# A change to a kernel

A Trainium2 kernel in raw Bass. Each change is traced through the code before it is run; then its result is given, and at the end why.

## The inputs

From the reference program:

~~~python
kernel_name = 'mk_sandwich_d1_jaxref_r8_91a45b'
~~~

The reference program's inputs, by name, type and shape:

~~~text
L0_attn_hidden_states: float32 [4, 512, 512]
L0_attn_q_codes: int32 [512, 4096]
L0_attn_q_scales: float32 [4, 4096]
L0_attn_k_codes: int32 [512, 1024]
L0_attn_k_scales: float32 [4, 1024]
L0_attn_v_codes: int32 [512, 1024]
L0_attn_v_scales: float32 [4, 1024]
L0_attn_o_codes: int32 [4096, 512]
L0_attn_o_scales: float32 [32, 512]
L0_ffn_gate_w: int32 [1376, 512]
L0_ffn_gate_s: float32 [1376]
L0_ffn_up_w: int32 [1376, 512]
L0_ffn_up_s: float32 [1376]
L0_ffn_down_w: int32 [512, 1376]
L0_ffn_down_s: float32 [512]
~~~

## The kernel

This version passes the check below. Parts that the changes do not touch are left out, as marked.

~~~python
from contextlib import ExitStack
import concourse.bass as bass
from concourse import mybir
F32 = mybir.dt.float32
F16 = mybir.dt.float16
I32 = mybir.dt.int32
ALU = mybir.AluOpType
ACT = mybir.ActivationFunctionType
AX = mybir.AxisListType.X
P = 128
NB, S, D = 4, 512, 512
NH, NKV, HD = 32, 8, 128
GS = 128
HG = NH // NKV
KT = D // P
TT = S // P
NT = NB * TT
UNITS = NKV * NB
QW, KW = HG * HD, HD
GW = QW + 2 * KW
DFF = 1376
FT = -(-DFF // P)
FLAST = DFF - (FT - 1) * P
EPS = 1e-5
X_UP = 16.0
W_UP = 1024.0
P_UP = 4096.0
O_UP = 16.0
H_DOWN = 1.0 / 16.0
QK_UP = 16.0
SCORE_SCALE = float(HD) ** -0.5 / (QK_UP * QK_UP)
MASKED = 32768.0
GROUPS = ((3,), (2,), (1, 0))
NG = len(GROUPS)
S_AT = {3: (0, 0), 2: (1, 0), 1: (2, 0), 0: (2, 256)}
T_AT = {3: (0, 0), 2: (1, 0), 1: (0, 0), 0: (0, 256)}
P_AT = {3: 0, 2: 512, 1: 896, 0: 1152}
PW = 1280
DONE = (1, 2, 4)
FULL = (("K",), ("V", "Q0"), ("Q1",), ("Q2", "Q3"))
LAST = (("Y0",), ("X0", "Y1"), ("X1", "Y2"), ("X2", "Y3"))
START = ("K", "V", "Q0", "Q1", "Q2", "Q3")
def sequence(slots):
    return tuple(x for pieces in slots for x in ("O0", "O1", "O2") + pieces + ("O3",))
def made(U, r, h, slots, back=0):
    if h < back:
        U, r, h, slots = U - 1, 1 - r, h + HG, FULL
    names, result = sequence(slots), []
    for piece in slots[h - back]:
        if piece[0] in "KVQ":
            at = names.index(piece)
            upto = [name for name in names[:at + 1] if name[0] in "KVQ"]
            result.append((U + 1, 1 - r, piece, at % 2, pieces_before(U) + len(upto),
                           act_before(U) + sum(map(act_takes, upto))))
    return result
def pieces_before(U):
    return len(START) * (U + 1)
def outs_before(U):
    return 16 * U - 4
def act_takes(piece):
    return 1 if piece == "V" else 2
def act_before(U):
    return 11 * (U + 1)
def rope_index(V, piece):
    return 5 * V + (0 if piece == "K" else 1 + int(piece[1]))
def after(eng, sem, value):
    if isinstance(value, int) and value <= 0:
        return
    eng.wait_ge(sem, value)
def flat(ap):
    return ap.rearrange("p a w -> p (a w)")
def layer(nc, x, w_codes, w_scales, o_codes, o_scales,
          gate_t, gate_s, up_t, up_s, down_t, down_s, cos_t, sin_t, ident_in, mask_in, out):
    ctx = ExitStack()
    with ctx:
        def sem(name):
            return ctx.enter_context(nc.semaphore(name))
        def psum(name, shape):
            return ctx.enter_context(nc.psum_tensor(name, shape, F32))
        def sb(name, shape, dt, where=ctx):
            return where.enter_context(nc.sbuf_tensor(name, shape, dt))
        ps_s = psum("ps_s", [P, 3, 512])
        ps_o = psum("ps_o", [P, 512])
        ps_t = psum("ps_t", [P, 2, 512])
        ps_p = psum("ps_p", [P, 2, 512])
        gu_bank = [ps_s[:, 0, :], ps_s[:, 1, :], ps_s[:, 2, :], ps_o[:, :]]
        y = sb("y", [P, NB, KT, S], F32)
        x_hi = sb("x_hi", [P, KT, NB * S], F16)
        x_lo = sb("x_lo", [P, KT, NB * S], F16)
        ffn_w = sb("ffn_w", [P, 2 * KT * DFF + FT * D], F16)
        gate_w = ffn_w[:, 0:KT * DFF].rearrange("p (k f) -> p k f", k=KT)
        up_w = ffn_w[:, KT * DFF:2 * KT * DFF].rearrange("p (k f) -> p k f", k=KT)
        down_w = ffn_w[:, 2 * KT * DFF:].rearrange("p (k d) -> p k d", k=FT)
        xs = ffn_w[:, 0:2 * NT * D].bitcast(F32).rearrange("p (t d) -> p t d", d=D)
        gate_f = sb("gate_f", [P, FT], F32)
        up_f = sb("up_f", [P, FT], F32)
        down_f = sb("down_f", [P, D], F32)
        ident = sb("ident", [P, P], F32)
        stats = sb("stats", [P, 4, 6], F32)
        mv = sb("mv", [P, 4, 2], F32)
        ve = sb("ve", [P, 4], F32)
        rstd = sb("rstd", [P, 4], F32)
        minus_half = sb("minus_half", [P, 4], F32)
        swap = sb("swap", [P, 2, S], F32)
        rot = sb("rot", [P, 2, S], F32)
# ... lines 106 to 161 left out
        xt_ps = sem("xt_ps")
        xt_hi = sem("xt_hi")
        xt_lo = sem("xt_lo")
        w_cent = sem("w_cent")
        w_prod = sem("w_prod")
        w_hid = sem("w_hid")
        w_lod = sem("w_lod")
        o_cent = sem("o_cent")
        piece_ps = sem("piece_ps")
# ... lines 171 to 209 left out
        def w_product(n):
            return prob[:, n % 2, 0:GW] if isinstance(n, int) and n < KT else w_val[:, :]
        block = ctx.enter_context(nc.Block())
        @block.sync
        def _(sp):
            def load_x(b):
                sp.dma_start(xs[:, b * TT:(b + 1) * TT, :],
                             x[b].rearrange("(t p) d -> p t d", p=P)).then_inc(x_in[b], 16)
            def load_w(n, buf):
                after(sp, w_prod, n - 1)
                sp.sem_inc(sp_passed)
                G, k = (n >> 2) & (NKV - 1), n & (KT - 1)
                sp.dma_start(w_code[:, buf, :],
                             w_codes[bass.ds(G, 1), bass.ds(k * P, P), :].rearrange("a p w -> p (a w)")
                             ).then_inc(w_in[buf], 16)
                sp.dma_start(w_scale[:, buf, :],
                             w_scales[bass.ds(G, 1), bass.ds(k, 1), :].rearrange("a k w -> (a k) w").to_broadcast([P, GW])
                             ).then_inc(w_in[buf], 16)
            def load_o(m, buf):
                after(sp, o_cent, m - 1)
                sp.sem_inc(sp_passed)
                H = m & (NH - 1)
                sp.dma_start(o_code[:, buf, :], o_codes[bass.ds(H * P, P), :]).then_inc(o_in[buf], 16)
            for i in range(TT):
                sp.dma_start(xs[:, i, :], x[0, i * P:(i + 1) * P, :]).then_inc(x0_in[i], 16)
            load_w(0, 0)
            sp.dma_start(ident[:, :], ident_in).then_inc(const_in, 16)
            load_w(1, 1)
            load_w(2, 0)
# ... lines 239 to 254 left out
            def unit(U, r):
                load_w(U + 6, r % 2)
                load_o(U + 5, (r + 1) % 2)
# ... lines 258 to 260 left out
            def load_res(t):
                after(sp, m_res, t - 1)
                sp.dma_start(xres[:, t % 2, :], x[t // TT, (t % TT) * P:(t % TT + 1) * P, :]).then_inc(res_in[t % 2], 16)
            sp.wait_ge(rot_sum, 5 * UNITS)
# ... lines 265 to 277 left out
        def _(pool):
            pool.memset(minus_half[:, :], -0.5).then_inc(half_set, 1)
            pool.wait_ge(half_set, 1)
            def rstd_batch(b):
                pool.wait_ge(ln_ve, b + 1)
                pool.tensor_tensor(rstd[:, :], ve[:, :], minus_half[:, :], ALU.pow).then_inc(ln_rstd, 1)
            def dequant_w(n, buf):
                pool.wait_ge(w_in[buf], 32 * ((n >> 1) + 1))
                after(pool, w_lod, n)
                pool.sem_inc(pool_passed)
                pool.tensor_scalar(w_val[:, :], w_code[:, buf, :], -8.0, 1.0, ALU.add, ALU.mult).then_inc(w_cent, 1)
                pool.wait_ge(w_cent, n - KT + 1)
                pool.tensor_tensor(w_val[:, :], w_val[:, :], w_scale[:, buf, :], ALU.mult).then_inc(w_prod, 1)
            def rotate(V, vpar, piece, acted, taken):
                buf = rope_index(vpar, piece) % 2
                pool.wait_ge(piece_act, acted)
                pool.tensor_tensor(swap[:, buf, :], swap[:, buf, :], sin[:, :], ALU.mult).then_inc(sin_done, 1)
                pool.wait_ge(piece_dve, taken)
                pool.wait_ge(sin_done, rope_index(V, piece) + 1)
                pool.tensor_tensor(rot[:, buf, :], rot[:, buf, :], swap[:, buf, :], ALU.add).then_inc(rot_sum, 1)
            def normalise(n, hp):
                pool.wait_ge(inv_done, n + 1)
                pool.sem_inc(pool_passed)
                for group in GROUPS:
                    for i in group:
                        a = P_AT[i]
                        t = prob[:, hp, a:a + (i + 1) * P]
                        pool.tensor_scalar(t, t, inv_sum[:, hp, i:i + 1], P_UP, ALU.mult, ALU.mult).then_inc(norm_done, 1)
            def start_piece(j):
                if START[j] != "V":
                    rotate(0, 0, START[j], sum(map(act_takes, START[:j + 1])), j + 1)
            for b in range(NB):
                pool.memset(y[:, b, :, :], 0.0).then_inc(y_zero, 1)
            rstd_batch(0)
            rstd_batch(1)
            pool.wait_ge(table_in, 64)
            start_piece(0)
            start_piece(1)
            rstd_batch(2)
            start_piece(2)
            start_piece(3)
            rstd_batch(3)
            start_piece(4)
            normalise(0, 0)
            start_piece(5)
            dequant_w(4, 0)
            def power(q):
                pool.wait_ge(m_ve, q + 1)
                pool.tensor_tensor(rstd[:, q % 4:q % 4 + 1], ve[:, q % 4:q % 4 + 1], minus_half[:, 0:1],
                                   ALU.pow).then_inc(m_rstd, 1)
            def unit(U, r, slots, last=False, first=False):
                for h in range(HG):
                    if not (first and h == 0):
                        for V, vpar, piece, bank, taken, acted in made(U, r, h, slots, 1):
                            if piece != "V":
                                rotate(V, vpar, piece, acted, taken)
                    if not (last and h == HG - 1):
                        normalise(U * HG + h + 1, (h + 1) % 2)
                    for piece in slots[h]:
                        if piece[0] == "Y":
                            power(2 * int(piece[1]))
                            power(2 * int(piece[1]) + 1)
                    if h == 1 and not last:
                        dequant_w(U + 5, (r + 1) % 2)
            unit(0, 0, FULL, first=True)
            unit(1, 1, FULL)
            pool.wait_ge(xt_lo, NT)
            pool.dma_start(gate_w[:, :, :], gate_t.rearrange("(k p) f -> p k f", p=P)).then_inc(ffn_in, 16)
            pool.dma_start(up_w[:, :, :], up_t.rearrange("(k p) f -> p k f", p=P)).then_inc(ffn_in, 16)
# ... lines 347 to 352 left out
            unit(UNITS - 2, 0, FULL)
            unit(UNITS - 1, 1, LAST, last=True)
            for q in range(2 * TT, 3 * NT):
                power(q)
        @block.scalar
        def _(act):
            def w_high(n):
                act.wait_ge(w_prod, n + 1)
                act.activation(flat(w_hi[:, bass.ds(n & (2 * KT - 1), 1), :]), w_product(n), ACT.Copy,
                               scale=W_UP).then_inc(w_hid, 1)
            def o_centre(m, buf):
                act.wait_ge(o_in[buf], 16 * ((m >> 1) + 1))
                act.activation(flat(wo[:, bass.ds(m & (2 * HG - 1), 1), :]), o_code[:, buf, :], ACT.Copy,
                               bias=-8.0).then_inc(o_cent, 1)
            def xt_high(b):
                for t in range(b * TT, (b + 1) * TT):
                    act.wait_ge(xt_ps, t + 1)
                    act.activation(x_hi[:, :, t * P:(t + 1) * P],
                                   ps_t[:, t % 2, :].rearrange("p (k c) -> p k c", k=KT),
                                   ACT.Copy, scale=X_UP).then_inc(xt_hi, 1)
            def rope_high(V, vpar, piece):
                buf = rope_index(vpar, piece) % 2
                if piece == "K":
                    dst = k_hi[:, vpar, :]
                    after(act, s_ps, (V - 1) * HG * NG)
                else:
                    dst = q_hi[:, int(piece[1]), :]
                    after(act, s_ps, ((V - 1) * HG + int(piece[1]) + 1) * NG)
                act.wait_ge(rot_sum, rope_index(V, piece) + 1)
                act.activation(dst, rot[:, buf, :], ACT.Copy).then_inc(rot_hi, 1)
            def take(V, vpar, piece, bank, n):
                act.wait_ge(piece_ps, n + 1)
                if piece == "V":
                    after(act, ot_ps, (V - 1) * HG)
                    act.activation(v_hi[:, vpar, :], ps_p[:, bank, :], ACT.Copy,
                                   scale=1.0 / (X_UP * W_UP)).then_inc(piece_act, 1)
                else:
                    buf = rope_index(vpar, piece) % 2
                    after(act, rot_sum, rope_index(V, piece) - 1)
                    act.activation(swap[0:64, buf, :], ps_p[64:128, bank, :], ACT.Copy).then_inc(piece_act, 1)
                    act.activation(swap[64:128, buf, :], ps_p[0:64, bank, :], ACT.Copy).then_inc(piece_act, 1)
            def start_piece(j):
                take(0, 0, START[j], j % 2, j)
                if j and START[j - 1] != "V":
                    rope_high(0, 0, START[j - 1])
            def exps(n, hp):
                act.wait_ge(bias_done, n + 1)
                after(act, t_ps, (n - 1) * NG)
                for group in GROUPS:
                    for i in group:
                        bank, col = S_AT[i]
                        w = (i + 1) * P
                        act.activation(prob[:, hp, P_AT[i]:P_AT[i] + w], ps_s[:, bank, col:col + w], ACT.Exp,
                                       bias=exp_bias[:, hp, i:i + 1], scale=SCORE_SCALE,
                                       accum_out=exp_sum[:, hp, i:i + 1]).then_inc(exp_done, 1)
            def pt_high(n, g):
                act.wait_ge(t_ps, n * NG + g + 1)
                after(act, ot_ps, n)
                for i in GROUPS[g]:
                    bank, col = T_AT[i]
                    act.activation(pt_hi[:, 0:i + 1, i * P:(i + 1) * P],
                                   ps_t[:, bank, col:col + (i + 1) * P].rearrange("p (j c) -> p j c", j=i + 1),
                                   ACT.Copy).then_inc(pt_hid, 1)
            def ot_high(n, hp):
                act.wait_ge(ot_ps, n + 1)
                after(act, o_ps, (n - 1) * KT)
                act.activation(ot_hi[:, hp, :], ps_o[:, :], ACT.Copy, scale=O_UP / P_UP).then_inc(ot_hid, 1)
            def xn_high(t, bank):
                act.wait_ge(m_xt, t + 1)
                act.activation(x_hi[:, :, t * P:(t + 1) * P], bank.rearrange("p (k c) -> p k c", k=KT),
                               ACT.Copy, scale=X_UP).then_inc(m_xhi, 1)
            act.wait_ge(const_in, 16)
            act.activation(big_id[:, :], ident[:, :], ACT.Copy, scale=MASKED).then_inc(mask_set, 1)
            w_high(0)
            xt_high(0)
            for n in range(1, KT):
                w_high(n)
            start_piece(0)
            start_piece(1)
            xt_high(1)
            start_piece(2)
            start_piece(3)
            xt_high(2)
            act.wait_ge(table_in, 64)
            act.activation(mask[:, :], mask_f[:, :], ACT.Copy, scale=-MASKED).then_inc(mask_set, 1)
            act.mul(wo_scale[:, :, :], wo_scale[:, :, :], 1.0 / O_UP).then_inc(sc_cv, 1)
            o_centre(0, 0)
            start_piece(4)
            exps(0, 0)
            o_centre(1, 1)
            start_piece(5)
            xt_high(3)
            rope_high(0, 0, START[-1])
            o_centre(2, 0)
            w_high(4)
            o_centre(3, 1)
            def ffn_scales():
                act.wait_ge(sc_in, 48)
                act.mul(gate_f[:, :], gate_f[:, :], 1.0 / X_UP).then_inc(sc_cv, 1)
                act.mul(up_f[:, :], up_f[:, :], H_DOWN / X_UP).then_inc(sc_cv, 1)
                act.mul(down_f[:, :], down_f[:, :], 1.0 / H_DOWN).then_inc(sc_cv, 1)
            def unit(U, r, slots, last=False, first=False):
                for h in range(HG):
                    n = U * HG + h
                    if h == 3 and not last:
                        after(act, o_ps, outs_before(U) + 4)
                        o_centre(U + 4, r % 2)
                    pt_high(n, 0)
                    if h == 2 and not last:
                        act.wait_ge(piece_ps, pieces_before(U))
                        w_high(U + 5)
                    pt_high(n, 1)
                    pt_high(n, 2)
                    if not (first and h == 0):
                        for V, vpar, piece, bank, taken, acted in made(U, r, h, slots, 1):
                            if piece != "V":
                                rope_high(V, vpar, piece)
                    if not (last and h == HG - 1):
                        exps(n + 1, (h + 1) % 2)
                    for V, vpar, piece, bank, taken, acted in made(U, r, h, slots):
                        take(V, vpar, piece, bank, taken - 1)
                    for piece in slots[h]:
                        if piece[0] == "X":
                            xn_high(int(piece[1]), ps_p[:, sequence(slots).index(piece) % 2, :])
                    ot_high(n, h % 2)
            unit(0, 0, FULL, first=True)
# ... lines 479 to 484 left out
            unit(UNITS - 1, 1, LAST, last=True)
            xn_high(TT - 1, ps_t[:, 1, :])
            act.wait_ge(sc_cv, 4)
            def hidden_high(c, f):
                j = c * FT + f
                rows = P if f < FT - 1 else FLAST
                act.wait_ge(hid_done, j + 1)
                after(act, d_ps, c * TT)
                act.activation(h_hi[0:rows, f, :], hid[0:rows, j % 2, :], ACT.Copy).then_inc(h_hid, 1)
            for c in range(NB):
                for f in range(FT):
                    j = c * FT + f
                    rows = P if f < FT - 1 else FLAST
                    if c + 1 < NB and f in (4, 6, 8, 10):
                        xn_high((c + 1) * TT + (f - 4) // 2, ps_t[:, 1, :])
                    act.wait_ge(g_ps, j + 1)
                    after(act, hid_done, j - 1)
                    act.activation(silu[0:rows, j % 2, :], gu_bank[2 * (j % 2)][0:rows, :], ACT.Silu,
                                   scale=gate_f[0:rows, f:f + 1]).then_inc(silu_done, 1)
                    if f:
                        hidden_high(c, f - 1)
                hidden_high(c, FT - 1)
        @block.tensor
        def _(pe):
            pe.wait_ge(const_in, 16)
            def xt(b):
                for t in range(b * TT, (b + 1) * TT):
                    pe.wait_ge(ln_done, t + 1)
                    after(pe, xt_lo, t - 1)
                    for k in range(KT):
                        mm = pe.transpose(ps_t[:, t % 2, k * P:(k + 1) * P], xs[:, t, k * P:(k + 1) * P], ident[:, :])
                    mm.then_inc(xt_ps, 1)
            def project(V, piece, bank):
                a = QW if piece == "K" else int(piece[1]) * HD
                w0 = ((V >> 2) & 1) * KT
                x0 = (V & (NB - 1)) * S
                for k in range(KT):
                    wh, wl = flat(w_hi[:, bass.ds(w0 + k, 1), a:a + HD]), flat(w_lo[:, bass.ds(w0 + k, 1), a:a + HD])
                    xh, xl = x_hi[:, k, bass.ds(x0, S)], x_lo[:, k, bass.ds(x0, S)]
                    pe.matmul(ps_p[:, bank, :], wh, xh, start=(k == 0), stop=False)
                    pe.matmul(ps_p[:, bank, :], wh, xl, start=False, stop=False)
                    mm = pe.matmul(ps_p[:, bank, :], wl, xh, start=False, stop=(k == KT - 1))
                mm.then_inc(piece_ps, 1)
            def project_v(V, bank):
                w0 = ((V >> 2) & 1) * KT
                x0 = (V & (NB - 1)) * S
                a = QW + KW
                for i in range(TT):
                    o = ps_p[:, bank, i * HD:(i + 1) * HD]
                    for k in range(KT):
                        wh, wl = flat(w_hi[:, bass.ds(w0 + k, 1), a:a + HD]), flat(w_lo[:, bass.ds(w0 + k, 1), a:a + HD])
                        xh, xl = x_hi[:, k, bass.ds(x0 + i * P, P)], x_lo[:, k, bass.ds(x0 + i * P, P)]
                        pe.matmul(o, xh, wh, start=(k == 0), stop=False)
                        pe.matmul(o, xh, wl, start=False, stop=False)
                        mm = pe.matmul(o, xl, wh, start=False, stop=(k == KT - 1))
                mm.then_inc(piece_ps, 1)
            def output(U, h, hp, nt, bank):
                w = flat(wo[:, bass.ds(((U >> 2) & 1) * HG + h, 1), nt * P:(nt + 1) * P])
                pe.matmul(ps_p[:, bank, :], w, ot_hi[:, hp, :], start=True, stop=False)
                pe.matmul(ps_p[:, bank, :], w, ot_lo[:, hp, :], start=False, stop=True).then_inc(o_ps, 1)
            def scores(n, U, upar, h, g):
                if g == 0:
                    pe.wait_ge(rot_lo, rope_index(U, f"Q{h}") + 1)
                    after(pe, exp_done, n * TT)
                for i in GROUPS[g]:
                    bank, col = S_AT[i]
                    w = (i + 1) * P
                    o = ps_s[:, bank, col:col + w]
                    qh, ql = q_hi[:, h, i * P:(i + 1) * P], q_lo[:, h, i * P:(i + 1) * P]
                    pe.matmul(o, qh, k_hi[:, upar, 0:w], start=True, stop=False)
                    pe.matmul(o, qh, k_lo[:, upar, 0:w], start=False, stop=False)
                    pe.matmul(o, ql, k_hi[:, upar, 0:w], start=False, stop=False)
                    mm = pe.matmul(ps_s[:, bank, col + i * P:col + w], big_id[:, :], mask[:, :],
                                   start=False, stop=True)
                mm.then_inc(s_ps, 1)
            def transposes(n, hp, g):
                pe.wait_ge(norm_done, n * TT + DONE[g])
                after(pe, pt_lod, n * TT + DONE[0] if g == 2 else n * TT)
                for i in GROUPS[g]:
                    bank, col = T_AT[i]
                    for j in range(i + 1):
                        mm = pe.transpose(ps_t[:, bank, col + j * P:col + (j + 1) * P],
                                          prob[:, hp, P_AT[i] + j * P:P_AT[i] + (j + 1) * P], ident[:, :])
                mm.then_inc(t_ps, 1)
            def attend(n, U, upar):
                pe.wait_ge(pt_lod, (n + 1) * TT)
                pe.wait_ge(piece_dve, pieces_before(U - 1) + 2)
                after(pe, ot_lod, n)
                for j in range(TT):
                    o = ps_o[:, j * P:S]
                    vh, vl = v_hi[:, upar, j * HD:(j + 1) * HD], v_lo[:, upar, j * HD:(j + 1) * HD]
                    pe.matmul(o, vh, pt_hi[:, j, j * P:S], start=(j == 0), stop=False)
                    pe.matmul(o, vh, pt_lo[:, j, j * P:S], start=False, stop=False)
                    mm = pe.matmul(o, vl, pt_hi[:, j, j * P:S], start=False, stop=(j == TT - 1))
                mm.then_inc(ot_ps, 1)
            def turn_y(t, bank):
                for k in range(KT):
                    mm = pe.transpose(bank[:, k * P:(k + 1) * P],
                                      y[:, t // TT, k, (t % TT) * P:(t % TT + 1) * P], ident[:, :])
                mm.then_inc(y_ps, 1)
            def turn_xn(t, bank):
                pe.wait_ge(m_xn, t + 1)
                for k in range(KT):
                    mm = pe.transpose(bank[:, k * P:(k + 1) * P], xn[:, t % 2, k * P:(k + 1) * P], ident[:, :])
                mm.then_inc(m_xt, 1)
            def start_piece(j):
                after(pe, piece_dve, j - 1)
                if j == 0:
                    pe.wait_ge(w_lod, KT)
                (project_v(0, j % 2) if START[j] == "V" else project(0, START[j], j % 2))
            xt(0)
            start_piece(0)
            start_piece(1)
            xt(1)
            start_piece(2)
            start_piece(3)
            xt(2)
            start_piece(4)
            pe.wait_ge(mask_set, 2)
            for g in range(NG):
                scores(0, 0, 0, 0, g)
            start_piece(5)
            xt(3)
            def unit(U, r, slots, last=False, first=False):
                names = sequence(slots)
                idx = 0
                def bank_free():
                    if first and idx < 6:
                        return
                    ahead = (sequence(FULL)[-2:] + names)[idx]
                    if idx < 2:
                        outs, pieces = outs_before(U), pieces_before(U)
                    else:
                        outs = outs_before(U) + sum(q[0] == "O" for q in names[:idx - 1])
                        pieces = pieces_before(U) + sum(q[0] in "KVQ" for q in names[:idx - 1])
                    if ahead[0] == "O":
                        after(pe, o_add, outs)
                    elif ahead[0] == "Y":
                        pe.wait_ge(y_read, int(ahead[1]) + 1)
                    elif ahead[0] == "X":
                        pe.wait_ge(m_xlo, int(ahead[1]) + 1)
                    else:
                        pe.wait_ge(piece_dve, pieces)
                def out_tile(n, h, nt):
                    nonlocal idx
                    if not (first and h == 0):
                        bank_free()
                        pe.wait_ge(ot_lod, n)
                        if h == 0:
                            output(U - 1, HG - 1, 1, nt, idx % 2)
                        else:
                            pe.wait_ge(o_cent, U + 4)
                            output(U, h - 1, (h - 1) % 2, nt, idx % 2)
                    idx += 1
                for h in range(HG):
                    n = U * HG + h
                    more = not (last and h == HG - 1)
                    nxt = (n + 1, U, r, h + 1) if h < HG - 1 else (n + 1, U + 1, (r + 1) % 2, 0)
                    if more:
                        scores(*nxt, 0)
                    if first and h == 0:
                        pe.wait_ge(xt_lo, NT)
                    transposes(n, h % 2, 0)
                    transposes(n, h % 2, 1)
# ... lines 649 to 656 left out
                    for piece in slots[h]:
                        bank_free()
                        bank = ps_p[:, idx % 2, :]
                        if piece[0] == "Y":
                            turn_y(int(piece[1]), bank)
                        elif piece[0] == "X":
                            turn_xn(int(piece[1]), bank)
                        else:
                            pe.wait_ge(w_lod, U + 5)
                            (project_v(U + 1, idx % 2) if piece == "V" else project(U + 1, piece, idx % 2))
                        idx += 1
# ... lines 668 to 679 left out
            for nt in range(KT):
                pe.wait_ge(o_add, outs - 4 + max(0, nt - 1))
                output(UNITS - 1, HG - 1, 1, nt, nt % 2)
            turn_xn(TT - 1, ps_t[:, 1, :])
            pe.wait_ge(ffn_in, 64)
            for c in range(NB):
                for f in range(FT):
                    j = c * FT + f
                    rows = P if f < FT - 1 else FLAST
                    if c + 1 < NB and f in (1, 3, 5, 7):
                        t = (c + 1) * TT + f // 2
                        pe.wait_ge(y_read, t)
                        if t == (NB - 1) * TT:
                            pe.wait_ge(o_add, outs)
                        turn_y(t, ps_t[:, 0, :])
                    if c + 1 < NB and f in (4, 6, 8, 10):
                        t = (c + 1) * TT + (f - 4) // 2
                        pe.wait_ge(m_xlo, t)
                        turn_xn(t, ps_t[:, 1, :])
                    if f == 0:
                        pe.wait_ge(m_xlo, (c + 1) * TT)
                    after(pe, silu_done, j - 1)
                    after(pe, hid_done, j - 1)
                    for w, bank, done in ((gate_w, 2 * (j % 2), g_ps), (up_w, 2 * (j % 2) + 1, u_ps)):
                        o = gu_bank[bank][0:rows, :]
                        for k in range(KT):
                            wk = w[:, k, f * P:f * P + rows]
                            pe.matmul(o, wk, x_hi[:, k, c * S:(c + 1) * S], start=(k == 0), stop=False)
                            mm = pe.matmul(o, wk, x_lo[:, k, c * S:(c + 1) * S], start=False, stop=(k == KT - 1))
                        mm.then_inc(done, 1)
                for i in range(TT):
                    t = c * TT + i
                    after(pe, z_done, t - 1)
                    if t < 2:
                        pe.wait_ge(o_add, outs)
                    for f in range(FT):
# ... lines 716 to 719 left out
                        pe.matmul(ps_p[:, t % 2, :], h_hi[0:rows, f, i * P:(i + 1) * P], w, start=(f == 0), stop=False)
                        mm = pe.matmul(ps_p[:, t % 2, :], h_lo[0:rows, f, i * P:(i + 1) * P], w,
                                       start=False, stop=(f == FT - 1))
                    mm.then_inc(d_ps, 1)
        @block.vector
        def _(dve):
            def w_low(n):
                dve.wait_ge(w_hid, n + 1)
                at = bass.ds(n & (2 * KT - 1), 1)
                dve.scalar_tensor_tensor(flat(w_lo[:, at, :]), w_product(n), W_UP, flat(w_hi[:, at, :]),
                                         ALU.mult, ALU.subtract).then_inc(w_lod, 1)
            def dequant(n):
                dve.wait_ge(w_in[n % 2], 32 * (n // 2 + 1))
                after(dve, w_lod, n - 1)
                dve.scalar_tensor_tensor(w_product(n), w_code[:, n % 2, :], -8.0, w_scale[:, n % 2, :],
                                         ALU.add, ALU.mult).then_inc(w_prod, 1)
            def norm_stats(b):
                for i in range(TT):
                    dve.wait_ge(x_in[b], 16) if b else dve.wait_ge(x0_in[i], 16)
                    dve.bn_stats(stats[:, i, :], xs[:, b * TT + i, :]).then_inc(ln_stat, 1)
                for i in range(TT):
                    dve.wait_ge(ln_stat, 2 * TT * b + TT)
                    dve.bn_aggr(mv[:, i, :], stats[:, i, :]).then_inc(ln_stat, 1)
                dve.wait_ge(ln_stat, 2 * TT * (b + 1))
                dve.tensor_scalar(ve[:, :], mv[:, :, 1], EPS, None, ALU.add).then_inc(ln_ve, 1)
            def norm_rows(b):
                dve.wait_ge(ln_rstd, b + 1)
                for i in range(TT):
                    t = b * TT + i
                    dve.tensor_scalar(xs[:, t, :], xs[:, t, :], mv[:, i, 0:1], rstd[:, i:i + 1],
                                      ALU.subtract, ALU.mult).then_inc(ln_done, 1)
            def xt_low(b):
                for t in range(b * TT, (b + 1) * TT):
                    dve.wait_ge(xt_hi, t + 1)
                    dve.scalar_tensor_tensor(x_lo[:, :, t * P:(t + 1) * P],
                                             ps_t[:, t % 2, :].rearrange("p (k c) -> p k c", k=KT), X_UP,
                                             x_hi[:, :, t * P:(t + 1) * P], ALU.mult, ALU.subtract).then_inc(xt_lo, 1)
            def take(V, vpar, piece, bank, acted):
                dve.wait_ge(piece_act, acted)
                if piece == "V":
                    dve.scalar_tensor_tensor(v_lo[:, vpar, :], ps_p[:, bank, :], 1.0 / (X_UP * W_UP),
                                             v_hi[:, vpar, :], ALU.mult, ALU.subtract).then_inc(piece_dve, 1)
                else:
                    buf = rope_index(vpar, piece) % 2
                    after(dve, rot_lo, rope_index(V, piece) - 1)
                    dve.tensor_tensor(rot[:, buf, :], ps_p[:, bank, :], cos[:, :], ALU.mult).then_inc(piece_dve, 1)
            def rope_low(V, vpar, piece):
                buf = rope_index(vpar, piece) % 2
                hi, lo = (k_hi[:, vpar, :], k_lo[:, vpar, :]) if piece == "K" else \
                    (q_hi[:, int(piece[1]), :], q_lo[:, int(piece[1]), :])
                dve.wait_ge(rot_hi, rope_index(V, piece) + 1)
                dve.tensor_tensor(lo, rot[:, buf, :], hi, ALU.subtract).then_inc(rot_lo, 1)
            def start_piece(j):
                if j == 0:
                    dve.wait_ge(table_in, 64)
                take(0, 0, START[j], j % 2, sum(map(act_takes, START[:j + 1])))
                if j and START[j - 1] != "V":
                    rope_low(0, 0, START[j - 1])
            def add_output(U, h, nt, bank, n):
                dve.wait_ge(o_ps, n + 1)
                tile = flat(y[:, bass.ds(U & (NB - 1), 1), nt, :])
                scale = wo_scale[:, bass.ds(((U >> 2) & (NKV - 1)) * HG + h, 1), nt]
                dve.scalar_tensor_tensor(tile, ps_p[:, bank, :], scale, tile, ALU.mult, ALU.add).then_inc(o_add, 1)
            def maxima(n, hp, g):
                dve.wait_ge(s_ps, n * NG + g + 1)
                for i in GROUPS[g]:
                    bank, col = S_AT[i]
                    dve.tensor_reduce(neg_max[:, hp, i:i + 1], ps_s[:, bank, col:col + (i + 1) * P], AX, ALU.max,
                                      negate=True).then_inc(max_done, 1)
            def bias(n, hp):
                dve.wait_ge(max_done, (n + 1) * TT)
                after(dve, exp_done, (n - 1) * TT)
                dve.tensor_scalar(exp_bias[:, hp, :], neg_max[:, hp, :], SCORE_SCALE, None, ALU.mult).then_inc(bias_done, 1)
            def invert(n, hp):
                dve.wait_ge(exp_done, (n + 1) * TT)
                dve.reciprocal(inv_sum[:, hp, :], exp_sum[:, hp, :]).then_inc(inv_done, 1)
            def pt_low(n, g):
                dve.wait_ge(pt_hid, n * TT + DONE[g])
                for i in GROUPS[g]:
                    bank, col = T_AT[i]
                    dve.tensor_tensor(pt_lo[:, 0:i + 1, i * P:(i + 1) * P],
                                      ps_t[:, bank, col:col + (i + 1) * P].rearrange("p (j c) -> p j c", j=i + 1),
                                      pt_hi[:, 0:i + 1, i * P:(i + 1) * P], ALU.subtract).then_inc(pt_lod, 1)
            def ot_low(n, hp):
                dve.wait_ge(ot_hid, n + 1)
                dve.scalar_tensor_tensor(ot_lo[:, hp, :], ps_o[:, :], O_UP / P_UP, ot_hi[:, hp, :],
                                         ALU.mult, ALU.subtract).then_inc(ot_lod, 1)
            norm_stats(0)
            dequant(0)
            norm_rows(0)
            dequant(1)
            w_low(0)
            xt_low(0)
            dequant(2)
            w_low(1)
            dequant(3)
            w_low(2)
            w_low(3)
            norm_stats(1)
            start_piece(0)
            norm_rows(1)
            start_piece(1)
            norm_stats(2)
            xt_low(1)
            start_piece(2)
            norm_rows(2)
            start_piece(3)
            norm_stats(3)
            xt_low(2)
            start_piece(4)
            norm_rows(3)
            for g in range(NG):
                maxima(0, 0, g)
            bias(0, 0)
            start_piece(5)
            invert(0, 0)
            xt_low(3)
            rope_low(0, 0, START[-1])
            w_low(4)
            dve.wait_ge(y_zero, NB)
            dve.wait_ge(sc_cv, 1)
            step, asked = [0], [0]
            def link(ins):
                step[0] += 1
                ins.then_inc(m_step, 1)
                dve.wait_ge(m_step, step[0])
            def statistics(source):
                q = asked[0] % 4
                asked[0] += 1
                link(dve.bn_stats(stats[:, q, :], source))
                link(dve.bn_aggr(mv[:, q, :], stats[:, q, :]))
                dve.tensor_scalar(ve[:, q:q + 1], mv[:, q, 1:2], EPS, None, ALU.add).then_inc(m_ve, 1)
                return q
            def rows_of(t):
                return y[:, t // TT, :, (t % TT) * P:(t % TT + 1) * P]
            def into_rows(t, bank):
                dve.wait_ge(y_ps, t + 1)
                q = statistics(bank)
                dve.wait_ge(m_rstd, asked[0])
                dve.tensor_scalar(rows_of(t), bank.rearrange("p (k c) -> p k c", k=KT), mv[:, q, 0:1],
                                  rstd[:, q:q + 1], ALU.subtract, ALU.mult).then_inc(y_read, 1)
                dve.wait_ge(res_in[t % 2], 16 * (t // 2 + 1))
                dve.wait_ge(y_read, t + 1)
                dve.tensor_tensor(rows_of(t), rows_of(t), xres[:, t % 2, :].rearrange("p (k c) -> p k c", k=KT),
                                  ALU.add).then_inc(m_res, 1)
                dve.wait_ge(m_res, t + 1)
                return statistics(rows_of(t))
            def to_xn(t, q):
                dve.wait_ge(m_rstd, asked[0])
                after(dve, m_xt, t - 1)
                dve.tensor_scalar(xn[:, t % 2, :].rearrange("p (k c) -> p k c", k=KT), rows_of(t), mv[:, q, 0:1],
                                  rstd[:, q:q + 1], ALU.subtract, ALU.mult).then_inc(m_xn, 1)
            def xn_low(t, bank):
                dve.wait_ge(m_xhi, t + 1)
                dve.scalar_tensor_tensor(x_lo[:, :, t * P:(t + 1) * P], bank.rearrange("p (k c) -> p k c", k=KT), X_UP,
                                         x_hi[:, :, t * P:(t + 1) * P], ALU.mult, ALU.subtract).then_inc(m_xlo, 1)
            def unit(U, r, slots, last=False, first=False):
                names = sequence(slots)
                def out_tile(h, nt):
                    at = [i for i, name in enumerate(names) if name == f"O{nt}"][h]
                    before = outs_before(U) + h * KT + nt
                    if h:
                        add_output(U, h - 1, nt, at % 2, before)
                    elif not first:
                        add_output(U - 1, HG - 1, nt, at % 2, before)
                for h in range(HG):
                    n = U * HG + h
                    hp = (h + 1) % 2
                    more = not (last and h == HG - 1)
                    taken_now = made(U, r, h, slots)
                    early = taken_now[:-1] if len(slots[h]) == 2 and not last else []
                    if more:
                        maxima(n + 1, hp, 0)
                    pt_low(n, 0)
                    out_tile(h, 0)
                    out_tile(h, 1)
                    if more:
                        maxima(n + 1, hp, 1)
                        maxima(n + 1, hp, 2)
                        bias(n + 1, hp)
                    out_tile(h, 2)
                    pt_low(n, 1)
                    pt_low(n, 2)
                    if not (first and h == 0):
                        for V, vpar, piece, bank, taken, acted in made(U, r, h, slots, 1):
                            if piece != "V":
                                rope_low(V, vpar, piece)
                    if more:
                        invert(n + 1, hp)
                    if h == 3 and not last:
                        w_low(U + 5)
                    for V, vpar, piece, bank, taken, acted in early:
                        take(V, vpar, piece, bank, acted)
                    for piece in slots[h]:
                        if piece[0] == "X":
                            xn_low(int(piece[1]), ps_p[:, names.index(piece) % 2, :])
                        elif piece[0] == "Y":
                            q = into_rows(int(piece[1]), ps_p[:, names.index(piece) % 2, :])
                    out_tile(h, 3)
                    for V, vpar, piece, bank, taken, acted in taken_now[len(early):]:
                        take(V, vpar, piece, bank, acted)
                    for piece in slots[h]:
                        if piece[0] == "Y":
                            to_xn(int(piece[1]), q)
                    ot_low(n, h % 2)
            unit(0, 0, FULL, first=True)
# ... lines 926 to 933 left out
            def hidden_low(c, f):
                j = c * FT + f
                rows = P if f < FT - 1 else FLAST
                dve.wait_ge(h_hid, j + 1)
                dve.tensor_tensor(h_lo[0:rows, f, :], hid[0:rows, j % 2, :], h_hi[0:rows, f, :],
                                  ALU.subtract).then_inc(h_lod, 1)
            xn_low(TT - 1, ps_t[:, 1, :])
            dve.wait_ge(sc_cv, 4)
            def finish(t, q):
                i = t % TT
                dve.wait_ge(m_rstd, asked[0])
                link(dve.tensor_scalar(z[:, i, :], z[:, i, :], mv[:, q, 0:1], rstd[:, q:q + 1],
                                       ALU.subtract, ALU.mult))
                zi = z[:, i, :].rearrange("p (k c) -> p k c", k=KT)
                dve.tensor_tensor(zi, zi, rows_of(t), ALU.add).then_inc(out_rdy, 1)
            for c in range(NB):
                for f in range(FT):
                    j = c * FT + f
                    rows = P if f < FT - 1 else FLAST
                    if c + 1 < NB and f in (4, 6, 8, 10):
                        xn_low((c + 1) * TT + (f - 4) // 2, ps_t[:, 1, :])
                    dve.wait_ge(silu_done, j + 1)
                    dve.wait_ge(u_ps, j + 1)
                    after(dve, h_lod, j - 1)
                    dve.scalar_tensor_tensor(hid[0:rows, j % 2, :], gu_bank[2 * (j % 2) + 1][0:rows, :],
                                             up_f[0:rows, f:f + 1], silu[0:rows, j % 2, :],
                                             ALU.mult, ALU.mult).then_inc(hid_done, 1)
                    if f:
                        hidden_low(c, f - 1)
                    if c + 1 < NB and f in (1, 3, 5, 7):
                        q = into_rows((c + 1) * TT + f // 2, ps_t[:, 0, :])
                    if c + 1 < NB and f in (2, 4, 6, 8):
                        to_xn((c + 1) * TT + f // 2 - 1, q)
# ... lines 967 to 974 left out
def rope_tables():
    import numpy as np
    f32 = np.float32
    inv = f32(1.0) / f32(10000.0) ** (np.arange(0, HD, 2, dtype=f32) / f32(HD))
    angle = np.arange(S, dtype=f32)[:, None] * inv[None, :]
    up = f32(QK_UP / (X_UP * W_UP))
    cos, sin = np.cos(angle).T * up, np.sin(angle).T * up
    return np.concatenate([cos, cos]).astype(f32), np.concatenate([-sin, sin]).astype(f32)
def halves(a):
    import numpy as np
    r, c = a.shape
    return np.ascontiguousarray(a.reshape(r, c // HD, HD // 2, 2).transpose(0, 1, 3, 2).reshape(r, c))
def by_group(*arrays):
    import numpy as np
    return np.concatenate([a.reshape(a.shape[0], NKV, -1).transpose(1, 0, 2) for a in arrays], axis=2)
def by_partition(scales):
    import numpy as np
    return np.pad(scales, (0, FT * P - DFF)).reshape(FT, P).T
def kernel(**inputs):
# ... lines 994 to 1012 left out
    args = [nc.dram_tensor(k, v.shape, mybir.dt.from_np(v.dtype), kind="ExternalInput").ap() for k, v in arrays.items()]
    out = nc.dram_tensor("out", (NB, S, D), F32, kind="ExternalOutput").ap()
# ... lines 1015 to 1017 left out
~~~

## The check

Each version is built for the chip and then run in the instruction-level simulator with its race detector on. The run must end, and the outputs must be finite and agree with the reference within bounds. A version can fail by a data race, a semaphore race, a deadlock, NaN or inf, wrong values, a read of memory that it has not written, or a refusal by the build. The simulator fills memory that was never written with NaN and refuses most reads of bytes that still belong to an earlier tile.

## Change 1, to the kernel above

~~~diff
--- before.py
+++ after.py
@@ -84,6 +84,7 @@
         ps_t = psum("ps_t", [P, 2, 512])
         ps_p = psum("ps_p", [P, 2, 512])
         gu_bank = [ps_s[:, 0, :], ps_s[:, 1, :], ps_s[:, 2, :], ps_o[:, :]]
+        row_bank = [ps_t[:, 0, :], ps_t[:, 1, :], ps_o[:, :]]
         y = sb("y", [P, NB, KT, S], F32)
         x_hi = sb("x_hi", [P, KT, NB * S], F16)
         x_lo = sb("x_lo", [P, KT, NB * S], F16)
@@ -312,15 +313,15 @@
             rstd_batch(1)
             pool.wait_ge(table_in, 64)
             start_piece(0)
+            rstd_batch(2)
             start_piece(1)
-            rstd_batch(2)
             start_piece(2)
             start_piece(3)
             rstd_batch(3)
+            dequant_w(4, 0)
             start_piece(4)
             normalise(0, 0)
             start_piece(5)
-            dequant_w(4, 0)
             def power(q):
                 pool.wait_ge(m_ve, q + 1)
                 pool.tensor_tensor(rstd[:, q % 4:q % 4 + 1], ve[:, q % 4:q % 4 + 1], minus_half[:, 0:1],
@@ -368,7 +369,7 @@
                 for t in range(b * TT, (b + 1) * TT):
                     act.wait_ge(xt_ps, t + 1)
                     act.activation(x_hi[:, :, t * P:(t + 1) * P],
-                                   ps_t[:, t % 2, :].rearrange("p (k c) -> p k c", k=KT),
+                                   row_bank[t % 3].rearrange("p (k c) -> p k c", k=KT),
                                    ACT.Copy, scale=X_UP).then_inc(xt_hi, 1)
             def rope_high(V, vpar, piece):
                 buf = rope_index(vpar, piece) % 2
@@ -437,14 +438,14 @@
             act.activation(mask[:, :], mask_f[:, :], ACT.Copy, scale=-MASKED).then_inc(mask_set, 1)
             act.mul(wo_scale[:, :, :], wo_scale[:, :, :], 1.0 / O_UP).then_inc(sc_cv, 1)
             o_centre(0, 0)
+            w_high(4)
             start_piece(4)
+            xt_high(3)
             exps(0, 0)
+            start_piece(5)
             o_centre(1, 1)
-            start_piece(5)
-            xt_high(3)
             rope_high(0, 0, START[-1])
             o_centre(2, 0)
-            w_high(4)
             o_centre(3, 1)
             def ffn_scales():
                 act.wait_ge(sc_in, 48)
@@ -510,15 +511,17 @@
             def xt(b):
                 for t in range(b * TT, (b + 1) * TT):
                     pe.wait_ge(ln_done, t + 1)
-                    after(pe, xt_lo, t - 1)
+                    after(pe, xt_lo, t - 2)
                     for k in range(KT):
-                        mm = pe.transpose(ps_t[:, t % 2, k * P:(k + 1) * P], xs[:, t, k * P:(k + 1) * P], ident[:, :])
+                        mm = pe.transpose(row_bank[t % 3][:, k * P:(k + 1) * P], xs[:, t, k * P:(k + 1) * P], ident[:, :])
                     mm.then_inc(xt_ps, 1)
             def project(V, piece, bank):
                 a = QW if piece == "K" else int(piece[1]) * HD
                 w0 = ((V >> 2) & 1) * KT
                 x0 = (V & (NB - 1)) * S
                 for k in range(KT):
+                    if isinstance(V, int) and V == 0:
+                        pe.wait_ge(w_lod, k + 1)
                     wh, wl = flat(w_hi[:, bass.ds(w0 + k, 1), a:a + HD]), flat(w_lo[:, bass.ds(w0 + k, 1), a:a + HD])
                     xh, xl = x_hi[:, k, bass.ds(x0, S)], x_lo[:, k, bass.ds(x0, S)]
                     pe.matmul(ps_p[:, bank, :], wh, xh, start=(k == 0), stop=False)
@@ -590,7 +593,7 @@
             def start_piece(j):
                 after(pe, piece_dve, j - 1)
                 if j == 0:
-                    pe.wait_ge(w_lod, KT)
+                    pe.wait_ge(xt_lo, TT)
                 (project_v(0, j % 2) if START[j] == "V" else project(0, START[j], j % 2))
             xt(0)
             start_piece(0)
@@ -603,8 +606,8 @@
             pe.wait_ge(mask_set, 2)
             for g in range(NG):
                 scores(0, 0, 0, 0, g)
+            xt(3)
             start_piece(5)
-            xt(3)
             def unit(U, r, slots, last=False, first=False):
                 names = sequence(slots)
                 idx = 0
@@ -752,7 +755,7 @@
                 for t in range(b * TT, (b + 1) * TT):
                     dve.wait_ge(xt_hi, t + 1)
                     dve.scalar_tensor_tensor(x_lo[:, :, t * P:(t + 1) * P],
-                                             ps_t[:, t % 2, :].rearrange("p (k c) -> p k c", k=KT), X_UP,
+                                             row_bank[t % 3].rearrange("p (k c) -> p k c", k=KT), X_UP,
                                              x_hi[:, :, t * P:(t + 1) * P], ALU.mult, ALU.subtract).then_inc(xt_lo, 1)
             def take(V, vpar, piece, bank, acted):
                 dve.wait_ge(piece_act, acted)
@@ -816,26 +819,26 @@
             w_low(2)
             w_low(3)
             norm_stats(1)
+            norm_rows(1)
             start_piece(0)
-            norm_rows(1)
+            norm_stats(2)
             start_piece(1)
-            norm_stats(2)
             xt_low(1)
+            norm_rows(2)
             start_piece(2)
-            norm_rows(2)
+            norm_stats(3)
             start_piece(3)
-            norm_stats(3)
             xt_low(2)
+            norm_rows(3)
+            w_low(4)
             start_piece(4)
-            norm_rows(3)
             for g in range(NG):
                 maxima(0, 0, g)
             bias(0, 0)
+            xt_low(3)
+            invert(0, 0)
             start_piece(5)
-            invert(0, 0)
-            xt_low(3)
             rope_low(0, 0, START[-1])
-            w_low(4)
             dve.wait_ge(y_zero, NB)
             dve.wait_ge(sc_cv, 1)
             step, asked = [0], [0]
~~~

### Trace

1. The diff in order.
   - `row_bank` names `ps_t` banks 0 and 1 plus `ps_o`.
   - Pool: `rstd_batch(2)` comes before `start_piece(1)`, and `dequant_w(4, 0)` comes before `start_piece(4)`.
   - ACT: `xt_high` reads `row_bank[t % 3]`; `w_high(4)`, `xt_high(3)` and `start_piece(5)` come earlier, `o_centre(1, 1)` later.
   - PE: `xt` writes `row_bank[t % 3]` and waits `xt_lo` at t-2; `project` waits `w_lod` at k+1 when V is the int 0; `start_piece(0)` waits `xt_lo` TT; `xt(3)` precedes `start_piece(5)`.
   - DVE: `xt_low` reads `row_bank`; the `norm_*`, `xt_low(3)`, `invert` and `w_low(4)` calls are reordered.

2. `row_bank` shapes. Each entry is [P, 512] F32, one 2 KiB bank. PE writes four 128-column slices; ACT and DVE rearrange it into KT=4 by 128. All three engines may use PSUM. No memory is added.

3. Is a bank rewritten too early? t=0,1,2 take banks 0, 1 and `ps_o` with waits of -2, -1, 0, which are skipped. t=3 takes bank 0 and waits `xt_lo >= 1`, so tile 0 has been read by DVE. t=8 takes `ps_o` and waits 6, so tile 5 is finished. t=15 takes bank 0 and waits 13, so tile 12 is finished. DVE reads after `xt_hi`, so ACT's read is covered as well. At any moment PE fills a bank that neither reader holds. The count is exact for three banks.

4. Does `ps_o` meet its later user? `attend` for n=0 writes it after `pt_lod >= 4`. That follows `transposes(0, ...)`, before which PE waits `xt_lo >= NT` (16). All row tiles, t=14 in `ps_o` included, are consumed by then. The same wait covers `ps_t`. `scores` uses `ps_s` only. This closes.

5. First projection. The old wait `w_lod >= 4` also implied `xt_low(0)`, since DVE runs that before `w_low(1)`. The new code waits `xt_lo >= 4` outright, covering `x_hi` and `x_lo` columns 0:512. Then k=0 waits `w_lod >= 1`, k=3 waits 4; `w_low(k)` itself waits `w_hid >= k+1`, so both weight halves exist. `project_v(0, 1)` has no wait, but PE has already passed `w_lod >= 4` in piece K. The calls in `unit` have V of 1 or more, or a runtime value, and wait `w_lod` U+5 as before. `w_lod` is incremented by DVE alone, in order.

6. Statistics buffers. DVE now runs `norm_stats(1)`, `norm_rows(1)`, piece 0, `norm_stats(2)`. Could `ve` be rewritten while Pool reads batch 1? `norm_rows(1)` waits `ln_rstd >= 2`, so Pool has finished. Could Pool rewrite `rstd` under `norm_rows(1)`? `rstd_batch(2)` waits `ln_ve >= 3`, incremented after those DVE instructions. Batch 3 repeats this: `norm_rows(2)` comes before `norm_stats(3)`, whose `ln_ve` reaches 4. `mv` is overwritten only by the same engine after its readers, and each `bn_aggr` that overwrites it first waits `ln_stat` at a count that the new batch's `bn_stats`, issued after those readers, must reach; the step that writes `ve` has an `ln_stat` wait too.

7. Cycles through pieces 0 to 3. Piece K: PE to `piece_ps` 1, ACT to `piece_act` 2, DVE to `piece_dve` 1, Pool to `rot_sum` 1. Pool then waits `ln_ve >= 3`, while DVE goes straight from piece 0 to `norm_stats(2)`. DVE piece V needs `piece_act` 3 and `rot_hi` 1; ACT gives the first from `piece_ps` 2 and the second from `rot_sum` 1. PE `xt(1)` at t=7 waits `xt_lo >= 5`; ACT `xt_high(1)` and DVE `xt_low(1)` both follow piece 1, already issued by PE. `norm_rows(2)` needs `ln_rstd` 3, given by Pool before piece 2. Piece 2 on DVE needs `piece_act` 5; piece 3 needs 7 and `rot_hi` 2, and Pool's piece 2 gives `rot_sum` 2. `xt(2)` at t=11 waits 9, given by DVE's first tile of `xt_low(2)`.

8. Cycles round `w_low(4)`. Pool: `rstd_batch(3)` has `ln_ve` 4 from before DVE's piece 3. `dequant_w(4, 0)` waits `w_in[0] >= 96` and `w_lod >= 4`, and raises `w_prod` to 5. ACT `w_high(4)` waits that, then DVE `w_low(4)` waits `w_hid >= 5`. Only afterwards do ACT, DVE and Pool reach piece 4; PE's piece 4 needs only `piece_dve >= 3`. No edge returns from piece 4 on the printed engines.

9. Can the load of weight 4 depend on something now later? `load_w(4, 0)` waits `w_prod >= 3`, given by DVE. A `load_o(3, ...)` ahead of it on SP would wait `o_cent >= 2`, now behind `w_high(4)`. The SP order there lies in left-out lines 239 to 254; it stays open. Printed waits show no such dependence.

10. `w_val` and `prob`. Weight 4 uses `w_val`, whose only earlier named writer or reader is none; weights 0 to 3 use `prob`. `exps(0, 0)` overwrites `prob` after `bias_done` 1, which DVE raises after `w_low(3)`; `w_low(3)` waits `w_hid >= 4`, so `w_high(3)` is covered too. Whether `w_val` aliases another buffer is in left-out allocation lines. `w_hi` slot 4 does not touch slots 0 to 3, which PE still reads.

11. Tail of the prologue. PE `scores(0)` needs `rot_lo >= 2` (from piece 3) and `mask_set` 2, which ACT raises before `w_high(4)`. `maxima` and `bias` need only `s_ps` 3. PE `xt(3)` at t=12 waits `ln_done` 13 and `xt_lo` 10; at t=15 waits 13. ACT is in `xt_high(3)` and DVE in `xt_low(3)`, so tile 12 clears. ACT then runs `exps`, giving `exp_done` 4; DVE `invert` gives `inv_done` 1; Pool `normalise(0, 0)` proceeds. Piece 5 on PE waits `piece_dve >= 4`; ACT waits `piece_ps` 6 and `rot_sum` 3; `rope_high` Q2 needs `rot_sum` 4 from Pool's piece 4. DVE needs `piece_act` 11 and `rot_lo` 3. Pool then gives `rot_sum` 5 for Q3. The chain ends without a cycle.

12. Is `w_prod`, with two incrementing engines, ambiguous? DVE gives 1 to 4. Pool's fifth follows `w_lod >= 4`, which is after DVE's fourth. The sequence is total. `pool_passed` gets the same increments in total before the units.

13. Weighing. The riskiest new access is PE's write of t=14 into `ps_o` and its handover to `attend`; `pe.wait_ge(xt_lo, NT)` closes it, and the t-2 wait closes reuse. The remaining doubt is SP's unseen load order and the aliasing of `w_val`. The printed lines point to a clean run.

Verdict before the run: it passes the check (chance of passing: 87 in 100).

### Result

The version passed the check.

## Why change 1 passed

A near version failed with a data race:

~~~text
RaceCondition: Single-core race (core 0)
READ(x_hi) without proper synchronization with prior op WRITE(x_hi) which is Activation instruction #4, but this READ is only synchronized with Activation instructions through #3.
Prior Instruction I-850 : ACT Activation wait:S[xt_ps]>=2 out=[dt.float16@x_hi_set+128:[[8192, 128], [2048, 4], [1, 128]]] in=[dt.float32@ps_t_set+512:[[1024, 128], [1, 512]], 0, 16, 0] func=ActivationFunctionType.Copy  update:S[xt_hi]++1
[cut]
~~~

From that version to this one:

~~~diff
--- before.py
+++ after.py
@@ -593,4 +593,6 @@
             def start_piece(j):
                 after(pe, piece_dve, j - 1)
+                if j == 0:
+                    pe.wait_ge(xt_lo, TT)
                 (project_v(0, j % 2) if START[j] == "V" else project(0, START[j], j % 2))
             xt(0)
~~~

The place most likely to break is the first K projection. The old wait, `pe.wait_ge(w_lod, KT)`, covered more than weights: DVE runs `w_low(0)`, `xt_low(0)`, then `w_low(1)`, so a count of 4 also proved that tiles 0 to 3 of `x_hi` and `x_lo` were written. The new `pe.wait_ge(w_lod, k + 1)` gives only 1 at k=0, which DVE raises before `xt_low(0)`. The first matmul reads `x_hi` columns 0:512, all four tiles. `pe.wait_ge(xt_lo, TT)` restores the proof: `xt_low` follows `xt_hi` tile by tile.

The near version lacks just that wait, and its message fits. ACT's order is `big_id`, `w_high(0)`, then tile 0 (#3) and tile 1 (#4, `wait:S[xt_ps]>=2`, `x_hi_set+128`). PE's wait for t=3, `xt_lo >= 1`, orders it after #3, and `w_lod >= 1` only after #2, so tile 1 is unordered. The message cuts off the reader; the k=0 matmul of `project` is the likely one.

The deciding rule comes from code and message: a semaphore wait covers only what precedes the awaited increment. Bank reuse holds through t-2 over three banks, and `pe.wait_ge(xt_lo, NT)` guards the handover of `ps_o` to `attend`.

The trace in hindsight. Step 5 decided it: it saw that `w_lod >= 4` "also implied `xt_low(0)`" and matched the loss to the new `xt_lo` wait, exactly the fault of the near version. Steps 3 and 4 close three-bank reuse and the `ps_o` handover; the recounted waits (t=3 at 1, t=8 at 6, t=15 at 13) hold. The counts of steps 7, 8 and 11 also agree with the code.

Step 9 left the SP order, and step 10 the aliasing of `w_val`, on left-out lines. The pass settles both for the simulator only; a chip run is not run.

To carry over. When one semaphore wait is split into smaller per-step waits, list every buffer that the old count protected through the producer's program order, and find for each the wait that now covers its first read.
